# A change to a kernel

A Trainium2 kernel in raw Bass. Each change is traced through the code before it is run; then its result is given, and at the end why.

## The inputs

From the reference program:

~~~python
kernel_name = 'mk_decoder_preln_d1_seqx_r8_6ef2df'
~~~

The reference program's inputs, by name, type and shape:

~~~text
x: float32 [8, 256, 128]
ctx_1024: float32 [8, 1601, 128]
mask_Bx1x1xS2_ff0: float32 [8, 1, 1, 1601]
L0_attn_Wq: float32 [128, 128]
L0_attn_Wk: float32 [128, 128]
L0_attn_Wv: float32 [128, 128]
L0_attn_Wo: float32 [128, 128]
L0_attn_rel_emb: float32 [32, 16]
L0_xattn_cq_w: float32 [128, 128]
L0_xattn_cq_b: float32 [128]
L0_xattn_ck_w: float32 [128, 128]
L0_xattn_ck_b: float32 [128]
L0_xattn_cv_w: float32 [128, 128]
L0_xattn_cv_b: float32 [128]
L0_xattn_co_w: float32 [128, 128]
L0_xattn_co_b: float32 [128]
L0_xattn_co_g: float32 [128]
L0_xattn_co_be: float32 [128]
L0_xattn_sq_w: float32 [128, 128]
L0_xattn_sq_b: float32 [128]
L0_xattn_sk_w: float32 [128, 128]
L0_xattn_sk_b: float32 [128]
L0_xattn_sv_w: float32 [128, 128]
L0_xattn_sv_b: float32 [128]
L0_xattn_so_w: float32 [128, 128]
L0_xattn_so_b: float32 [128]
L0_xattn_so_g: float32 [128]
L0_xattn_so_be: float32 [128]
L0_xattn_fi_w: float32 [128, 512]
L0_xattn_fi_b: float32 [512]
L0_xattn_fo_w: float32 [512, 128]
L0_xattn_fo_b: float32 [128]
L0_xattn_fo_g: float32 [128]
L0_xattn_fo_be: float32 [128]
L0_ffn_w_gate: float32 [128, 8]
L0_ffn_w_gate_up: float32 [8, 128, 1024]
L0_ffn_w_down: float32 [8, 512, 128]
~~~

## The kernel

This version passes the check below. Parts that the changes do not touch are left out, as marked.

~~~python
import numpy as np
import concourse.bass as bass
from concourse import mybir
from contextlib import ExitStack
F32 = mybir.dt.float32
F32R = mybir.dt.float32r
BF16 = mybir.dt.bfloat16
U32 = mybir.dt.uint32
I32 = mybir.dt.int32
ALU = mybir.AluOpType
ACT = mybir.ActivationFunctionType
AX = mybir.AxisListType
B, S, D = 8, 256, 128
H, HD = 16, 8
NCTX = 1601
TOK = B * S
NT = TOK // 128
QT = S // 128
PAIRS = H // 2
TERMS_Q = (0, 0, 0, 1, 1, 2)
TERMS_K = (0, 1, 2, 0, 1, 0)
# ... lines 22 to 27 stand in the diff
FT = FF // 128
E = 8
RAWS = 4
SLOT_TILES = (2 * TOK + E * 127) // 128
EPS = 1e-5
NBUCKET = 32
NREL = 2 * S - 1
BW = S + 128
CTX_TILES = (NCTX + 127) // 128
LAST_BATCH = B - 1
MASK_COLS, MASK_REST = divmod(B * NCTX, 128)
# ... lines 39 to 43 left out
def head_selector():
    sel = np.zeros((128, 2, 2, 32), np.float32)
    for c in range(4):
        for parity in range(2):
            row = 2 * HD * parity + HD * (c % 2)
# ... lines 49 to 52 left out
class Build:
# ... lines 54 to 61 left out
    def sem(self, name, stack):
        self.names += 1
        if not self.sems:
            stack.callback(self.clear)
        self.sems.append(self.nc.alloc_semaphore(f"{name}_{self.names}"))
        return self.sems[-1]
# ... lines 68 to 71 left out
def allocate(k):
    nc = k.nc
    k.X = k.sb("X", [128, NT, D])
# ... lines 75 to 91 left out
    k.HALF = k.sb("HALF", [128, NT])
    k.BANK = [k.stack.enter_context(nc.psum_tensor(f"bank{i}", [128, 512], F32)) for i in range(8)]
# ... lines 94 to 98 left out
    k.dQ = [dram(f"q_parts{i}", [3, 2, HD, PAIRS, TOK], BF16) for i in range(3)]
    k.dK = [dram(f"k_parts{i}", [3, 2, HD, PAIRS, TOK], BF16) for i in range(3)]
    k.dC = dram("ctx_k_parts", [B, 3, 2, HD, PAIRS, NCTX], BF16)
    k.dX = dram("expert_tokens", [TOK, D], F32)
    k.dYS = dram("expert_rows", [2 * TOK + 128 * SLOT_TILES, D], F32)
    k.dMask = dram("mask_parts", [3, B * NCTX], BF16)
# ... lines 105 to 110 left out
def zeros(k, shape, ones=False):
    return bass.AP(tensor=k.ins["fills"].tensor, offset=int(ones) * (TOK // 2),
                   ap=[[0, n] for n in shape] + [[1, TOK // 2]])
def phase_setup(k):
    nc, I = k.nc, k.ins
    with ExitStack() as st:
# ... lines 117 to 125 left out
        mask = k.sb("mask", [128, MASK_COLS + MASK_REST], stack=st)
# ... lines 127 to 142 left out
                  bass.AP(tensor=I["mask"].tensor, offset=0, ap=[[MASK_COLS, 128], [1, MASK_COLS]])),
                 (mask[0:1, MASK_COLS:],
                  bass.AP(tensor=I["mask"].tensor, offset=128 * MASK_COLS, ap=[[MASK_REST, 1], [1, MASK_REST]])),
# ... lines 146 to 148 left out
        def _(sp):
            sp.wait_ge(mask_cleared, 1)
            for dst, src in loads:
                sp.dma_start(dst, src).then_inc(loaded, 16)
# ... lines 153 to 156 left out
            sp.dma_start(k.QP[ROW_MASK:ROW_MASK + 3, :, :, :].rearrange("r p s n -> r (p s) n").bitcast(F32),
                         zeros(k, [3, 2 * PAIRS], ones=True)).then_inc(stored, 16)
            sp.dma_start(k.KP[ROW_M:ROW_M + 3, :, :].bitcast(F32), zeros(k, [3, PAIRS], ones=True)).then_inc(stored, 16)
# ... lines 160 to 166 left out
        def _(pl):
            nc.gpsimd.memset(k.KP[96:128, :, :].bitcast(F32), 0.0).then_inc(cleared_pool, 1)
            pl.wait_ge(cleared_pool, 1)
            nc.gpsimd.memset(k.QP[:, 6:, :, :].bitcast(F32), 0.0).then_inc(cleared_pool, 1)
        @block.vector
        def _(v):
            nc.vector.memset(mask[:, MASK_COLS:], 0.0).then_inc(mask_cleared, 1)
            nc.vector.memset(k.HALF[:, :], -0.5)
            nc.vector.memset(k.QP[:, 0:6, :, :].bitcast(F32), 0.0).then_inc(cleared_v, 1)
# ... lines 176 to 195 left out
            for i in range(4):
                src = k.RING[2][:, 128 * i:128 * (i + 1)]
# ... lines 198 to 206 left out
        def _(pe):
# ... lines 208 to 217 left out
def phase_norm(k, src, dst, then_transpose=True):
    nc = k.nc
    with ExitStack() as st:
# ... lines 221 to 226 left out
        NG = NT // 4
        block = st.enter_context(nc.Block())
        @block.vector
        def _(v):
            def statistics(g):
                for t in range(4 * g, 4 * g + 4):
                    nc.vector.bn_stats(k.STAT[:, t, :], src[:, t, :]).then_inc(stats, 1)
# ... lines 234 to 251 left out
        def _(pl):
            for g in range(NG):
                four = slice(4 * g, 4 * g + 4)
                pl.wait_ge(eps_added, g + 1)
                nc.gpsimd.tensor_tensor(k.RSTD[:, four], k.RSTD[:, four], k.HALF[:, four], ALU.pow).then_inc(rstd, 1)
        @block.tensor
        def _(pe):
# ... lines 259 to 264 left out
        def _(act):
# ... lines 266 to 268 left out
def split_parts(eng, ns, sem, base, parts, x):
    ns.tensor_copy(parts[0], x).then_inc(sem, 1)
    eng.wait_ge(sem, base + 1)
    split_lower(eng, ns, sem, base + 1, parts, x)
def split_lower(eng, ns, sem, base, parts, x):
    ns.tensor_tensor(x, x, parts[0], ALU.subtract).then_inc(sem, 1)
    eng.wait_ge(sem, base + 1)
    ns.tensor_copy(parts[1], x).then_inc(sem, 1)
    eng.wait_ge(sem, base + 2)
    ns.tensor_tensor(parts[2], x, parts[1], ALU.subtract).then_inc(sem, 1)
def load_queries(k, sp, n, c, sem):
    dQ, tokens = k.dQ[n].ap().rearrange("a s d p n -> (a s d) p n"), slice(512 * c, 512 * (c + 1))
    for t, part in enumerate(TERMS_Q):
# ... lines 282 to 287 stand in the diff
        sp.dma_start(k.KP[r:r + TROWS * parts, :, tokens], dK[0:TROWS * parts, :, tokens]).then_inc(sem, 16)
def phase_projections(k, name, bq, bk, bv):
    nc = k.nc
    wq, n = WQ[name], {"A": 0, "S": 2}[name]
    items = [(what, c) for c in range(4) for what in "qk"]
    owner = [int(i in (2, 5)) for i in range(len(items))]
    turn = [owner[:i + 1].count(owner[i]) for i in range(len(items))]
    with ExitStack() as st:
        xf = k.sb("xf", [128, 4, 512], stack=st)
        parts = k.sb("parts", [128, 2, 3, TOK], BF16, stack=st)
# ... lines 298 to 305 left out
        def _(pe):
            for i, (what, c) in enumerate(items):
# ... lines 308 to 318 left out
        def _(act):
# ... lines 320 to 343 left out
        def _(v):
# ... lines 345 to 353 left out
        def _(pl):
# ... lines 355 to 357 left out
        def _(sp):
            made = 0
            if name == "S":
                sp.dma_start(k.QP[ROW_M:ROW_M + 3, :, :, :].rearrange("r p s n -> r (p s) n").bitcast(F32),
                         zeros(k, [3, 2 * PAIRS])).then_inc(stored, 16)
                made += 1
                sp.dma_start(k.KP[ROW_MASK:ROW_MASK + 3, :, :].bitcast(F32), zeros(k, [3, PAIRS])).then_inc(stored, 16)
# ... lines 365 to 376 left out
            sp.wait_ge(first_in, 16 * (len(K_RUNS) + 2 * len(TERMS_Q)))
NTILES = CTX_TILES
def batch_of(g):
    return divmod(g, PAIRS)
# ... lines 381 to 401 left out
def root(k, pl, g, eps_added, rstd):
    four = slice(4 * g, 4 * g + 4)
    pl.wait_ge(eps_added, g + 1)
    k.nc.gpsimd.tensor_tensor(k.RSTD[:, four], k.RSTD[:, four], k.HALF[:, four], ALU.pow).then_inc(rstd, 1)
def phase_self(k, name):
# ... lines 407 to 410 left out
    GRAIN, PM, SCORE = [k.BANK[0], k.BANK[1], k.PX], k.BANK[2], k.BANK[3:6]
# ... lines 412 to 426 left out
    turns = []
# ... lines 428 to 431 left out
    with ExitStack() as st:
# ... lines 433 to 437 left out
            y = k.sb("PT", [128, 4, 2 * S], stack=st)
# ... lines 439 to 441 left out
        PT = [xt[:, i, :] for i in range(4)] + [y[:, i, :] for i in range(4)]
        OT = more + [own[:, :]]
        MG = k.sb("MG", [128, 3, 2, 2, QT], stack=st)
        MN = k.sb("MN", [128, 3, 2, 2, QT], stack=st)
        MP = k.sb("MP", [128, 3, 8, 3], BF16, stack=st)
# ... lines 447 to 450 left out
        def sem(n):
            return k.sem(n, st)
        grain_made, grain_read, neg_ready, max_split = (sem(n) for n in
                                                        ("grain_made", "grain_read", "neg_ready", "max_split"))
        m_turned, m_rows, s_ready, exp_done = sem("m_turned"), sem("m_rows"), sem("s_ready"), sem("exp_done")
        pv_done, o_read, sums_turned = sem("pv_done"), sem("o_read"), sem("sums_turned")
        rec_done, sums_done = sem("rec_done"), sem("sums_done")
        qk_in = [sem(f"qk_in{c}") for c in range(4)]
        psum_cleared, zero_made = sem("psum_cleared"), sem("zero_made")
        bias_in = [sem(f"bias_in{p}") for p in range(PAIRS)] if bias else None
# ... lines 461 to 463 left out
        def copy_maxima(copy, eng, u):
            b, p = batch_of(2 * u)
            eng.wait_ge(m_turned, u + 1)
            copy(k.QP[ROW_M:ROW_M + 3, p:p + 2, :, b * S:(b + 1) * S],
                 PM[:, :].bitcast(BF16)[ROW_M:ROW_M + 3, :].rearrange("r (j s n) -> r j s n", j=2, s=2)
                 ).then_inc(m_rows, 1)
        @block.tensor
        def _(pe):
            def take_bank(what, n):
                if turn[what, n] >= 3:
                    old, m = turns[turn[what, n] - 3]
                    if old == "g":
                        pe.wait_ge(grain_read, m + 1)
                    else:
                        pe.wait_ge(sums_done, m + 1)
                return grain_bank(what, n)
            def grain(u, i):
                n = 4 * u + i
                b, p = batch_of(2 * u + i // 2)
                bank = take_bank("g", n)
                if b > 0 and b % 2 == 0 and p == 0 and i == 0:
                    pe.wait_ge(qk_in[b // 2], QK_LOADS)
                for qt in range(QT):
                    last = nc.tensor.matmul(bank[:, S * qt:S * (qt + 1)],
                                            k.QP[:, p, i % 2, b * S + 128 * qt:b * S + 128 * (qt + 1)],
                                            k.KP[:, p, b * S:(b + 1) * S], start=True, stop=True)
                last.then_inc(grain_made, 1)
            def scores(u, i):
                n, t = 4 * u + i, i % 2
                b, p = batch_of(2 * u + i // 2)
                if bias and b == 0 and t == 0:
                    pe.wait_ge(bias_in[p], 32)
                if i == 0:
                    pe.wait_ge(m_rows, u + 1)
                if n >= 3:
                    pe.wait_ge(exp_done, n - 2)
                bank = SCORE[n % 3]
                a = b * S + 128 * t
                last = nc.tensor.matmul(bank[:, :], k.KP[:, p, a:a + 128], k.QP[:, p, :, b * S:(b + 1) * S],
                                        start=True, stop=not bias)
                for part in range(2 if bias else 0):
                    last = nc.tensor.matmul(bank[:, :], k.FLIP[:, :],
                                            k.U[:, part, 2 * p:2 * p + 2, 128 - 128 * t:128 - 128 * t + S].bitcast(F32R),
                                            start=False, stop=(part == 1))
                last.then_inc(s_ready, 1)
            def values(u, i):
# ... lines 510 to 524 left out
            def max_rows(u, i):
                pe.wait_ge(max_split, 4 * (u + 1))
                if u > 0:
                    pe.wait_ge(m_rows, u)
# ... lines 529 to 533 left out
            def batch_sums(b, i):
                pe.wait_ge(o_read, PER_BATCH * (b + 1))
                head_sums(k, take_bank("c", b), ot, b).then_inc(sums_turned, 1)
            run(pe_plan, {"s": scores, "g": grain, "m": max_rows, "v": values, "c": batch_sums})
        @block.scalar
        def _(act):
            def exponentials(u, i):
                n = 4 * u + i
                act.wait_ge(s_ready, n + 1)
                if u >= 2:
                    act.wait_ge(pv_done, u - 1)
                nc.scalar.activation(PT[n % 8], SCORE[n % 3][:, :], ACT.Exp).then_inc(exp_done, 1)
            def read_sums(u, i):
# ... lines 547 to 549 left out
                nc.scalar.copy(OT[u % NO], k.PO[:, :]).then_inc(o_read, 1)
# ... lines 551 to 555 left out
        def _(v):
            nc.vector.memset(k.PO[:, :], 0.0).then_inc(psum_cleared, 1)
            def maxima(u, i):
                n, j, s = 4 * u + i, i // 2, i % 2
                p = (2 * u + j) % PAIRS
                if bias and u < PER_BATCH and s == 0:
                    v.wait_ge(bias_in[p], 32)
                if i == 0 and u >= 3:
                    if bias:
                        v.wait_ge(neg_ready, u - 2)
                    else:
                        v.wait_ge(max_split, 4 * (u - 2))
                if bias and n >= 2:
                    v.wait_ge(grain_read, n - 1)
                v.wait_ge(grain_made, n + 1)
                bank = grain_bank("g", n)
                if bias:
                    nc.vector.memset(TOUCH[0:1, n % 2:n % 2 + 1], 0.0)
                    for q in range(QT):
                        last = nc.vector.tensor_tensor_reduce(
                            out=JUNK[:, 2 * (n % 2) + q, :], in0=bank[:, S * q:S * (q + 1)],
                            in1=k.U[:, 0, 2 * p + s, 128 * q:128 * q + S][:, ::-1], scale=1.0, scalar=-3.0e38,
                            op0=ALU.add, op1=ALU.max, accum_out=MG[:, u % 3, j, s, q:q + 1])
                    last.then_inc(grain_read, 1)
                else:
                    nc.vector.tensor_reduce(MN[:, u % 3, j, s, :], bank[:, :].rearrange("p (q n) -> p q n", q=QT),
                                            AX.X, ALU.max, negate=True).then_inc(grain_read, 1)
# ... lines 583 to 588 left out
            def divide(b, i):
                bank = grain_bank("c", b)
# ... lines 591 to 593 left out
                nc.vector.reciprocal(REC, bank[:, S:2 * S]).then_inc(rec_done, 1)
# ... lines 595 to 604 left out
        def _(pl):
            nc.gpsimd.memset(ZERO[:, :], 0.0).then_inc(zero_made, 1)
            pl.wait_ge(zero_made, 1)
            def copy(out, x):
                return nc.gpsimd.tensor_tensor(out, x, ZERO[:, :].broadcast_to(list(x.shape)), ALU.add)
            def split_maxima(u, i):
# ... lines 611 to 617 left out
                parts = [MP[:, u % 3, :, a] for a in range(3)]
                copy(parts[0], x).then_inc(max_split, 1)
                pl.wait_ge(max_split, 4 * u + 1)
                nc.gpsimd.tensor_tensor(x, x, parts[0], ALU.subtract).then_inc(max_split, 1)
                pl.wait_ge(max_split, 4 * u + 2)
                copy(parts[1], x).then_inc(max_split, 1)
                pl.wait_ge(max_split, 4 * u + 3)
                nc.gpsimd.tensor_tensor(parts[2], x, parts[1], ALU.subtract).then_inc(max_split, 1)
            run(pool_plan, {"split": split_maxima})
        @block.sync
        def _(sp):
            if bias:
                for h in range(H):
                    src = bass.AP(tensor=k.dU.ap().tensor, offset=h * NREL, ap=[[1, 128], [H * NREL, 2], [1, BW]])
                    sp.dma_start(k.U[:, :, h, :], src).then_inc(bias_in[h // 2], 16)
            for c in range(1, 4):
                load_keys(k, sp, which, c, qk_in[c])
                load_queries(k, sp, which, c, qk_in[c])
V_BURSTS = (range(0, 4), range(4, 8), range(8, NTILES))
def cross_plan(p):
    T, G, LEAD = NTILES, 16, 3
    what, i = ("T", "T", "K", "K", "V", "V", None, None)[p], 2 * (p % 2)
    rounds = [(what, i, 0), (what, i + 1, 0)] if what else []
    bursts = {tiles[-1]: i for i, tiles in enumerate(V_BURSTS)}
# ... lines 642 to 648 stand in the diff
            if bursts[j] == 0 and p == 0:
                plan.append(("c", 0, 0))
# ... lines 651 to 663 stand in the diff
    return plan
def cross_steps(actions, plan=cross_plan):
    for step in range(-2, B * PAIRS + 1):
        b, p = divmod(step, PAIRS)
        for what, i, ahead in plan(p):
            if what not in actions:
                continue
            if what in ("T", "K", "V"):
                if 0 <= b < LAST_BATCH:
                    actions[what](b + 1, i)
            elif what == "c":
                if b > 0:
# ... lines 676 to 684 stand in the diff
    T, N, G = NTILES, NCTX, 16
# ... lines 686 to 692 stand in the diff
    GRAIN, RING = k.BANK[0:4], [k.BANK[4], k.BANK[5], k.PX]
    NG = len(GRAIN)
    TURNS = cross_ring()
    turn = {x: n for n, x in enumerate(TURNS)}
# ... lines 697 to 704 stand in the diff
        xt = k.XT[:, :].rearrange("p (r n) -> p r n", r=4)
        PT = [own[:, i, :] for i in range(NP - 2)] + [xt[:, 2, :], xt[:, 3, :]]
        KF = xt[:, 0:2, :]
        OT = k.sb("OT", [128, NO, S], stack=st)
        MG = k.sb("MG", [128, 4, 4, 4], stack=st)
        MN = k.sb("MN", [128, 4, 4], stack=st)
        MP = k.sb("MP", [128, 4, 4, 3], BF16, stack=st)
        REC = k.sb("REC", [128, S], stack=st)
        ZERO = k.sb("ZERO", [128, 1], stack=st)
        CN = k.sb("CN", [128, T, D], stack=st)
        CT = k.sb("CT", [128, T * 128], stack=st)
        KPARTS = k.sb("KPARTS", [128, 3, N], BF16, stack=st)
# ... lines 717 to 719 left out
        def sem(n):
            return k.sem(n, st)
        m_ready, m_read = sem("m_ready"), sem("m_read")
        neg_ready, max_split, m_turned, m_rows = sem("neg_ready"), sem("max_split"), sem("m_turned"), sem("m_rows")
        s_ready, exp_done, pv_done = sem("s_ready"), sem("exp_done"), sem("pv_done")
        o_read, sums_turned, rec_done, sums_done = sem("o_read"), sem("sums_turned"), sem("rec_done"), sem("sums_done")
        qk_in = [sem(f"qk_in{c}") for c in range(4)]
        vp_set, zero_made, psum_cleared = sem("vp_set"), sem("zero_made"), sem("psum_cleared")
        ctx_in, ctx_turned, ctx_t_taken = sem("ctx_in"), sem("ctx_turned"), sem("ctx_t_taken")
        k_made, k_taken, k_split, k_stored = sem("k_made"), sem("k_taken"), sem("k_split"), sem("k_stored")
# ... lines 730 to 736 stand in the diff
        kp_in = [sem(f"kp_in{p}") for p in range(PAIRS)]
        block = st.enter_context(nc.Block())
        @block.tensor
        def _(pe):
            def take_bank(what, unit, i):
                n = turn[what, unit, i]
                if n >= 3:
                    old, a, j = TURNS[n - 3]
                    if old == "s":
                        pe.wait_ge(exp_done, T * a + j + 1)
                    elif old == "m":
                        pe.wait_ge(m_rows, a + 1)
                    elif old == "c":
                        pe.wait_ge(sums_done, a + 1)
                    elif old == "T":
                        pe.wait_ge(ctx_t_taken, 4 * a + j + 1)
                    elif old == "K":
                        pe.wait_ge(k_taken, 4 * a + j + 1)
# ... lines 755 to 782 stand in the diff
                if i == 0:
                    if g > 0:
                        pe.wait_ge(o_read, g)
                    if p == 0:
# ... lines 787 to 805 stand in the diff
                pe.wait_ge(o_read, PAIRS * (b + 1))
                head_sums(k, take_bank("c", b, i), lambda g: OT[:, g % NO, :], b).then_inc(sums_turned, 1)
            def turn_context(b, i):
                if i == 0:
                    pe.wait_ge(ctx_in, 32 * (b + 1))
                bank = take_bank("T", b, i)
                for j, t in enumerate(fours[i]):
                    m = rows[t]
                    last = nc.tensor.transpose(bank[:, 128 * j:128 * j + m], CN[0:m, t, :], k.ID[0:m, 0:m])
                last.then_inc(ctx_turned, 1)
            def make_keys(b, i):
                if i == 0:
                    pe.wait_ge(ctx_t_taken, 4 * (b + 1))
                bank = take_bank("K", b, i)
                a, w = chunks[i]
                nc.tensor.matmul(bank[:, 0:w], k.WQK[:, WQ["C"] + 1, :], CT[:, a:a + w],
                                 start=True, stop=True).then_inc(k_made, 1)
            def make_values(b, i):
                bank = take_bank("V", b, i)
                for j, t in enumerate(fours[i]):
                    m = rows[t]
# ... lines 827 to 861 left out
            make_queries(1)
            make_keys(0, 3)
            for g in range(2, 4):
                turn_normed(g)
                make_queries(g)
            for i in range(4):
                make_values(0, i)
            cross_steps({"s": scores, "g": grain, "v": values, "m": max_rows, "c": batch_sums,
                         "T": turn_context, "K": make_keys, "V": make_values})
        @block.scalar
        def _(act):
            def exponentials(g, t):
                n = T * g + t
                act.wait_ge(s_ready, n + 1)
                if n >= NP:
                    old, tile = divmod(n - NP, T)
                    act.wait_ge(pv_done, NV * old + burst_of[tile] + 1)
                nc.scalar.activation(PT[n % NP][0:rows[t], :], bank_of("s", g, t)[0:rows[t], :],
                                     ACT.Exp).then_inc(exp_done, 1)
# ... lines 881 to 889 stand in the diff
                    act.wait_ge(sums_turned, (g - NO) // PAIRS + 1)
                nc.scalar.copy(OT[:, g % NO, :], k.PO[:, 0:S]).then_inc(o_read, 1)
            def take_turned(b, i):
                act.wait_ge(ctx_turned, 4 * b + i + 1)
                w = min(512, N - 512 * i)
                nc.scalar.copy(CT[:, 512 * i:512 * i + w], bank_of("T", b, i)[:, 0:w]).then_inc(ctx_t_taken, 1)
            def take_keys(b, i):
# ... lines 897 to 899 left out
                a, w = chunks[i]
                nc.scalar.activation(KF[:, i % 2, 0:w], bank_of("K", b, i)[:, 0:w], ACT.Identity,
                                     bias=k.COLS[:, COL["ck"]:COL["ck"] + 1]).then_inc(k_taken, 1)
            def take_first_keys(i):
# ... lines 904 to 906 left out
                a, w = chunks[i]
                for out in (KF0[:, i % 2, 0:w], KPARTS[:, 0, a:a + w]):
                    last = nc.scalar.activation(out, bank_of("K", 0, i)[:, 0:w], ACT.Identity,
                                                bias=k.COLS[:, COL["ck"]:COL["ck"] + 1])
                last.then_inc(k_taken, 1)
            def take_normed(g):
                act.wait_ge(y_turned, g + 1)
                nc.scalar.copy(k.XT[:, 512 * g:512 * (g + 1)], GRAIN[g][:, :]).then_inc(x_taken, 1)
            def take_queries(g):
                act.wait_ge(q_made, g + 1)
                for out in (QF[:, g, :], QPARTS[:, 0, 512 * g:512 * (g + 1)]):
                    last = nc.scalar.activation(out, GRAIN[g][:, :], ACT.Identity, scale=SCALE,
                                                bias=k.COLS[:, 8 + COL["cq"]:9 + COL["cq"]])
                last.then_inc(q_taken, 1)
            for i in range(4):
                take_turned(0, i)
# ... lines 923 to 929 left out
            take_first_keys(3)
            for g in range(2, 4):
                take_normed(g)
                take_queries(g)
# ... lines 934 to 951 stand in the diff
                    v.wait_ge(max_split, 4 * (g - 3))
                nc.vector.tensor_reduce(MN[:, g % 4, :], MG[:, g % 4, :, :], AX.X, ALU.max,
                                        negate=True).then_inc(neg_ready, 1)
            def divide(b, i):
                bank = bank_of("c", b, i)
                v.wait_ge(sums_turned, b + 1)
                nc.vector.reciprocal(REC[:, :], bank[:, S:2 * S]).then_inc(rec_done, 1)
                v.wait_ge(rec_done, b + 1)
                nc.vector.tensor_tensor(k.CAT[:, b * S:(b + 1) * S], bank[:, 0:S], REC[:, :],
                                        ALU.mult).then_inc(sums_done, 1)
            def take_values(b, i):
                bank = bank_of("V", b, i)
                v.wait_ge(v_made, 4 * b + i + 1)
                if i == 0 and b >= 2:
                    v.wait_ge(pv_done, NV * PAIRS * (b - 1))
                for j, t in enumerate(fours[i]):
                    m = rows[t]
                    last = nc.vector.tensor_tensor(VP[b % 2][0:m, t, :, 0:HD],
                                                   bank[0:m, 128 * j:128 * (j + 1)].rearrange("p (h d) -> p h d", h=H),
# ... lines 971 to 1002 left out
            v.wait_ge(late_in, 48)
# ... lines 1004 to 1007 left out
        def _(pl):
            nc.gpsimd.memset(ZERO[:, :], 0.0).then_inc(zero_made, 1)
            pl.wait_ge(zero_made, 1)
            def copy(out, x):
                return nc.gpsimd.tensor_tensor(out, x, ZERO[:, :].broadcast_to(list(x.shape)), ALU.add)
            def split_maxima(g, i):
# ... lines 1014 to 1016 left out
                x, parts = MN[:, g % 4, :], [MP[:, g % 4, :, a] for a in range(3)]
                copy(parts[0], x).then_inc(max_split, 1)
                pl.wait_ge(max_split, 4 * g + 1)
                nc.gpsimd.tensor_tensor(x, x, parts[0], ALU.subtract).then_inc(max_split, 1)
                pl.wait_ge(max_split, 4 * g + 2)
                copy(parts[1], x).then_inc(max_split, 1)
                pl.wait_ge(max_split, 4 * g + 3)
                nc.gpsimd.tensor_tensor(parts[2], x, parts[1], ALU.subtract).then_inc(max_split, 1)
            def split_keys(b, i):
# ... lines 1026 to 1030 left out
                x, parts = KF[:, i % 2, 0:w], [KPARTS[:, j, a:a + w] for j in range(3)]
                copy(parts[0], x).then_inc(k_split, 1)
                pl.wait_ge(k_split, done + 1)
                nc.gpsimd.tensor_tensor(x, x, parts[0], ALU.subtract).then_inc(k_split, 1)
                pl.wait_ge(k_split, done + 2)
                copy(parts[1], x).then_inc(k_split, 1)
                pl.wait_ge(k_split, done + 3)
                nc.gpsimd.tensor_tensor(parts[2], x, parts[1], ALU.subtract).then_inc(k_split, 1)
            def split_first_keys(i):
                a, w = chunks[i]
# ... lines 1041 to 1050 left out
            root(k, pl, 2, eps_added, rstd)
            nc.gpsimd.memset(VP[1][:, :, :, :], 1.0).then_inc(vp_set, 1)
            split_first_keys(2)
            root(k, pl, 3, eps_added, rstd)
            split_first_keys(3)
# ... lines 1056 to 1061 stand in the diff
            dC = k.dC.ap().rearrange("b a s d p n -> (b a s d) p n")
            full = NCTX // 128
            per_batch = 3 * TROWS
            def load_context(b):
                sp.dma_start(CN[:, 0:full, :], ctx[bass.ds(b * NCTX, full * 128), :]
                             .rearrange("(t p) d -> p t d", p=128)).then_inc(ctx_in, 16)
                sp.dma_start(CN[0:rows[full], full, :],
                             ctx[bass.ds(b * NCTX + full * 128, rows[full]), :]).then_inc(ctx_in, 16)
            def store_parts(b):
                if b == 0:
                    sp.wait_ge(k_first, 6)
                    sp.wait_ge(k_rest, 6)
                else:
                    sp.wait_ge(k_split, 16 * b)
                for a in range(3):
                    sp.dma_start(dC[bass.ds(b * per_batch + TROWS * a, TROWS), :, :].rearrange("r p n -> (r p) n"),
# ... lines 1078 to 1094 stand in the diff
            sp.wait_ge(q_split[0], 3)
            store_queries(0)
# ... lines 1097 to 1103 stand in the diff
            sp.wait_ge(q_split[0], 6)
            store_queries(1)
            for c in range(2, 4):
                sp.wait_ge(q_split[1], 3 * (c - 1))
                store_queries(c)
            for p in range(3, PAIRS):
# ... lines 1110 to 1116 stand in the diff
                    load_context(b + 2)
                store_parts(b + 1)
                for p in range(PAIRS):
                    sp.wait_ge(s_ready, T * (PAIRS * b + p + 1))
                    load_keys(b + 1, p)
def phase_output(k, o_weight, o_bias, residual, gain, beta, ffn=False, late=False):
    nc = k.nc
    with ExitStack() as st:
# ... lines 1125 to 1130 left out
        NG = NT // 4
        first_in = k.sem("first_in", st)
        block = st.enter_context(nc.Block())
        if ffn:
            @block.sync
            def _(sp):
# ... lines 1137 to 1141 left out
        if late:
            @block.sync
            def _(sp):
# ... lines 1145 to 1150 left out
        def _(pe):
# ... lines 1152 to 1186 left out
        def _(act):
# ... lines 1188 to 1200 left out
        def _(v):
            def join(g):
# ... lines 1203 to 1205 left out
                if gain is None:
                    nc.vector.tensor_tensor(k.X[:, four, :], ps, residual[:, four, :], ALU.add).then_inc(added, 1)
# ... lines 1208 to 1235 left out
            if ffn:
                v.wait_ge(done, NG)
                nc.vector.tensor_tensor(k.X[:, :, :], k.X[:, :, :], k.Y[:, :, :], ALU.add)
        @block.gpsimd
        def _(pl):
# ... lines 1241 to 1247 left out
            for g in range(NG):
                four = slice(4 * g, 4 * g + 4)
                pl.wait_ge(eps_added, g + 1)
                nc.gpsimd.tensor_tensor(k.RSTD[:, four], k.RSTD[:, four], k.HALF[:, four], ALU.pow).then_inc(rstd, 1)
# ... lines 1252 to 1265 left out
def phase_experts(k):
    nc = k.nc
    with ExitStack() as st:
# ... lines 1269 to 1322 left out
        G_BANK, U_BANK, Y_BANK = k.RING[0:2], k.RING[2:4], k.RING[6:8]
# ... lines 1324 to 1339 left out
        def _(sp):
# ... lines 1341 to 1346 left out
            rows = k.dYS.ap()[0:2 * TOK, :].rearrange("(t p c) d -> p t c d", p=128, c=2)
            for c in range(4):
                sp.dma_start(YF[:, 4 * c:4 * c + 4, :, :], rows[:, 4 * c:4 * c + 4, :, :]).then_inc(y_in[c], 16)
            out = k.out.rearrange("b (q p) d -> p (b q) d", p=128)
            for c in range(4):
                sp.wait_ge(added, c + 1)
                sp.dma_start(out[:, 4 * c:4 * c + 4, :], k.X[:, 4 * c:4 * c + 4, :]).then_inc(out_done, 16)
            sp.wait_ge(out_done, 64)
        @block.tensor
        def _(pe):
# ... lines 1357 to 1400 left out
            def down_products(j, e):
# ... lines 1402 to 1404 left out
                bank = Y_BANK[j % 2]
# ... lines 1406 to 1428 left out
        def _(act):
# ... lines 1430 to 1438 left out
            for c in range(2):
                half = slice(NT * c, NT * (c + 1))
# ... lines 1441 to 1470 left out
        def _(v):
# ... lines 1472 to 1476 left out
            V = nc.vector
# ... lines 1478 to 1586 left out
        def _(pl):
# ... lines 1588 to 1631 left out
            k.KP = k.sb("KP", [128, PAIRS, TOK], BF16, stack=st)
            k.QP = k.sb("QP", [128, PAIRS, 2, TOK], BF16, stack=st)
# ... lines 1634 to 1684 left out
~~~

## The check

Each version is built for the chip and then run in the instruction-level simulator with its race detector on. The run must end, and the outputs must be finite and agree with the reference within bounds. A version can fail by a data race, a semaphore race, a deadlock, NaN or inf, wrong values, a read of memory that it has not written, or a refusal by the build. The simulator fills memory that was never written with NaN and refuses most reads of bytes that still belong to an earlier tile.

## Change 1, to the kernel above

~~~diff
--- before.py
+++ after.py
@@ -22,6 +22,10 @@
 TROWS = 2 * HD
 ROW_M, ROW_MASK = TROWS * len(TERMS_Q), TROWS * len(TERMS_Q) + 3
 K_RUNS = ((0, 3), (3 * TROWS, 2), (5 * TROWS, 1))
+HALF, USED = 64, 54
+HALF_M, HALF_MASK = 32, 35
+HALF_Q = ((0, 0, 3), (24, 2, 1), (38, 1, 2))
+HALF_K = ((0, 0, 3), (24, 0, 1), (38, 0, 2))
 ONES = float(np.array([0x3F803F80], np.uint32).view(np.float32)[0])
 SCALE = float(HD) ** -0.5
 FF = 512
@@ -282,6 +286,13 @@
         for s in range(2):
             r, src = TROWS * t + HD * s, TROWS * part + HD * s
             sp.dma_start(k.QP[r:r + HD, :, s, tokens], dQ[src:src + HD, :, tokens]).then_inc(sem, 16)
+def load_half_queries(k, sp, n, c, sem):
+    for s in range(2):
+        for row, part, count in HALF_Q:
+            r = HALF * s + row
+            src = bass.AP(tensor=k.dQ[n].ap().tensor, offset=(2 * part + s) * HD * PAIRS * TOK + 512 * c,
+                          ap=[[0, count], [PAIRS * TOK, HD], [TOK, PAIRS], [1, 512]])
+            sp.dma_start(k.QP[r:r + HD * count, :, 0, 512 * c:512 * (c + 1)], src).then_inc(sem, 16)
 def load_keys(k, sp, n, c, sem):
     dK, tokens = k.dK[n].ap().rearrange("a s d p n -> (a s d) p n"), slice(512 * c, 512 * (c + 1))
     for r, parts in K_RUNS:
@@ -642,7 +653,8 @@
     plan = []
     for j in range(T):
         t = j + LEAD
-        plan.append(("s", t % T, t // T))
+        if t % T % 2 == 0:
+            plan.append(("s", t % T, t // T))
         if j in (2, 5) and rounds:
             plan.append(rounds[j // 4])
         if j in bursts:
@@ -651,13 +663,13 @@
             if bursts[j] == 1:
                 plan.append(("m", 0, 1))
             plan.append(("v", bursts[j], 0))
-        plan += [("g", g, 2) for g in range(G * j // T, G * (j + 1) // T)]
+        plan += [("g", 2 * g, 2) for g in range(G // 2 * j // T, G // 2 * (j + 1) // T)]
     return plan + [("o", 0, 0), ("neg", 0, 2), ("split", 0, 2)]
 def vector_plan(p):
     plan = []
     for item in cross_plan(p):
         if item[0] in ("V", "c"):
-            at = [i for i, x in enumerate(plan) if x[0] == "g"][-2:]
+            at = [i for i, x in enumerate(plan) if x[0] == "g"][-1:]
             plan.insert(at[0] if at else len(plan), item)
         else:
             plan.append(item)
@@ -676,9 +688,12 @@
                     actions[what](b - 1, i)
             elif 0 <= step + ahead < B * PAIRS:
                 actions[what](step + ahead, i)
+def pieces_of(i):
+    return (i, i + 1) if i < NTILES - 1 else (i,)
 def cross_ring():
     turns = [(what, 0, i) for what in "TKV" for i in range(4)]
-    cross_steps({what: lambda unit, i, what=what: turns.append((what, unit, i)) for what in "smcTKV"})
+    cross_steps({what: lambda unit, i, what=what: turns.append((what, unit, i)) for what in "mcTKV"} |
+                {"s": lambda unit, i: turns.extend(("s", unit, n) for n in pieces_of(i))})
     return turns
 def phase_cross(k):
     nc = k.nc
@@ -686,7 +701,7 @@
     rows = [min(128, N - 128 * t) for t in range(T)]
     CW = (NCTX + 3) // 4
     chunks = [(c * CW, min(CW, N - c * CW)) for c in range(4)]
-    grains = [(s, qt, a, w) for s in range(2) for qt in range(QT) for a, w in chunks]
+    grains = [(s, qt, u, a, w) for qt in range(QT) for u, (a, w) in enumerate(chunks) for s in range(2)]
     NV = len(V_BURSTS)
     burst_of = {t: i for i, tiles in enumerate(V_BURSTS) for t in tiles}
     NP, NO = 8, 10
@@ -697,8 +712,8 @@
     def bank_of(what, unit, i):
         return RING[turn[what, unit, i] % 3]
     fours = [list(range(t, min(t + 4, T))) for t in range(0, T, 4)]
-    LOADS = 16 * (len(K_RUNS) + 1)
-    Q_LOADS = 16 * 2 * len(TERMS_Q)
+    LOADS = 16 * 2 * (len(HALF_K) + 1)
+    Q_LOADS = 16 * 2 * len(HALF_Q)
     with ExitStack() as st:
         VP = [k.sb(f"VP{i}", [128, T, H, HD + 1], stack=st) for i in range(2)]
         own = k.sb("PT", [128, NP - 2, 2 * S], stack=st)
@@ -730,7 +745,7 @@
         v_made, v_taken = sem("v_made"), sem("v_taken")
         k_first, q_made, q_taken, q_stored = sem("k_first"), sem("q_made"), sem("q_taken"), sem("q_stored")
         q_split = [sem("q_split_first"), sem("q_split_rest")]
-        maxima_zero, late_in = sem("maxima_zero"), sem("late_in")
+        rows_set, late_in = sem("rows_set"), sem("late_in")
         k_rest, projected, added, stats, meanvar = (sem(n) for n in ("k_rest", "projected", "added", "stats", "meanvar"))
         eps_added, rstd, normed, y_turned, x_taken = (sem(n) for n in
                                                       ("eps_added", "rstd", "normed", "y_turned", "x_taken"))
@@ -755,28 +770,38 @@
                     else:
                         pe.wait_ge(v_taken, 4 * a + j + 1)
                 return RING[n % 3]
-            def grain(g, u):
-                n = G * g + u
+            def grain(g, first):
+                n = G * g + first
                 b, p = batch_of(g)
-                s, qt, a, w = grains[u]
                 if n >= NG:
-                    pe.wait_ge(m_read, n - NG + 1)
+                    pe.wait_ge(m_read, n - NG + 2)
                 if n == 0:
-                    pe.wait_ge(maxima_zero, 16)
+                    pe.wait_ge(rows_set, 80)
                     pe.wait_ge(q_taken, 4)
-                if p == 0 and u == 0 and b % 2 == 0:
+                if p == 0 and first == 0 and b % 2 == 0:
                     pe.wait_ge(qk_in[b // 2], Q_LOADS)
-                if u == 0:
+                if first == 0:
                     pe.wait_ge(kp_in[p], LOADS * (b + 1))
-                nc.tensor.matmul(GRAIN[n % NG][:, 0:w], k.QP[:, p, s, b * S + 128 * qt:b * S + 128 * (qt + 1)],
-                                 k.KP[:, p, a:a + w], start=True, stop=True).then_inc(m_ready, 1)
-            def scores(g, t):
+                for u in (first, first + 1):
+                    s, qt, _, a, w = grains[u]
+                    half = slice(HALF * s, HALF * s + USED)
+                    nc.tensor.matmul(GRAIN[(G * g + u) % NG][:, 0:w],
+                                     k.QP[half, p, 0, b * S + 128 * qt:b * S + 128 * (qt + 1)],
+                                     k.KP[half, p, a:a + w], start=True, stop=True).then_inc(m_ready, 1)
+            def scores(g, i):
                 b, p = batch_of(g)
-                if t == 0:
+                if i == 0:
                     pe.wait_ge(m_rows, g + 1)
-                bank = take_bank("s", g, t)
-                nc.tensor.matmul(bank[0:rows[t], :], k.KP[:, p, 128 * t:128 * t + rows[t]],
-                                 k.QP[:, p, :, b * S:(b + 1) * S], start=True, stop=True).then_inc(s_ready, 1)
+                banks = [take_bank("s", g, n) for n in pieces_of(i)]
+                for j in range(len(banks)):
+                    for s in range(2):
+                        half, t = slice(HALF * s, HALF * s + USED), i + j
+                        bank, at = (banks[s], j) if i < T - 1 else (banks[0], s)
+                        last = nc.tensor.matmul(bank[0:rows[t], S * at:S * (at + 1)],
+                                                k.KP[half, p, 128 * t:128 * t + rows[t]],
+                                                k.QP[half, p, 0, b * S:(b + 1) * S], start=True, stop=True)
+                        if j == len(banks) - 1 and (i < T - 1 or s == 1):
+                            last.then_inc(s_ready, 1)
             def values(g, i):
                 b, p = batch_of(g)
                 pe.wait_ge(exp_done, T * g + V_BURSTS[i][-1] + 1)
@@ -787,19 +812,21 @@
                         pe.wait_ge(v_taken, 4 * (b + 1))
                 for t in V_BURSTS[i]:
                     for s in range(2):
+                        n, at = (t - t % 2 + s, t % 2) if t < T - 1 else (t, s)
                         spans = [(t % 2, 0, S)] if t < T - 1 else [(0, 0, S // 2), (1, S // 2, S // 2)]
                         for half, q, w in spans:
                             c = 2 * half + s
                             last = nc.tensor.matmul(k.PO[32 * c:32 * c + HD + 1, q:q + w],
                                                     VP[b % 2][0:rows[t], t, 2 * p + s, :],
-                                                    PT[(T * g + t) % NP][0:rows[t], S * s + q:S * s + q + w],
+                                                    PT[(T * g + n) % NP][0:rows[t], S * at + q:S * at + q + w],
                                                     start=(t < 2), stop=(t >= T - 3), skip_group_check=True)
                 last.then_inc(pv_done, 1)
             def max_rows(g, i):
                 pe.wait_ge(max_split, 4 * (g + 1))
                 out = take_bank("m", g, i)[:, :].bitcast(BF16)
                 for j in range(4):
-                    last = nc.tensor.transpose(out[ROW_M:ROW_M + 3, 128 * j:128 * (j + 1)], MP[:, g % 4, j, :],
+                    r = HALF * (j // 2) + HALF_M
+                    last = nc.tensor.transpose(out[r:r + 3, 128 * (j % 2):128 * (j % 2 + 1)], MP[:, g % 4, j, :],
                                                k.IDB[:, :])
                 last.then_inc(m_turned, 1)
             def batch_sums(b, i):
@@ -881,9 +908,11 @@
             def place_maxima(g, i):
                 b, p = batch_of(g)
                 act.wait_ge(m_turned, g + 1)
-                nc.scalar.copy(k.QP[ROW_M:ROW_M + 3, p, :, b * S:(b + 1) * S],
-                               bank_of("m", g, i)[:, :].bitcast(BF16)[ROW_M:ROW_M + 3, 0:2 * S]
-                               .rearrange("r (s n) -> r s n", s=2)).then_inc(m_rows, 1)
+                for s in range(2):
+                    half_m = slice(HALF * s + HALF_M, HALF * s + HALF_M + 3)
+                    last = nc.scalar.copy(k.QP[half_m, p, 0, b * S:(b + 1) * S],
+                                          bank_of("m", g, i)[:, :].bitcast(BF16)[half_m, 0:S])
+                last.then_inc(m_rows, 1)
             def read_sums(g, i):
                 act.wait_ge(pv_done, NV * (g + 1))
                 if g >= NO:
@@ -934,18 +963,22 @@
             act.wait_ge(q_stored, 16 * 4)
             act.wait_ge(k_first, 6)
             act.wait_ge(k_rest, 6)
-            cross_steps({"s": exponentials, "m": place_maxima, "o": read_sums, "T": take_turned, "K": take_keys})
+            def piece_exponentials(g, i):
+                for n in pieces_of(i):
+                    exponentials(g, n)
+            cross_steps({"s": piece_exponentials, "m": place_maxima, "o": read_sums, "T": take_turned, "K": take_keys})
         @block.vector
         def _(v):
             nc.vector.memset(k.PO[:, :], 0.0).then_inc(psum_cleared, 1)
-            def maxima(g, u):
-                n = G * g + u
-                s, qt, a, w = grains[u]
-                if u == 0 and g >= 4:
+            def maxima(g, first):
+                if first == 0 and g >= 4:
                     v.wait_ge(neg_ready, g - 3)
-                v.wait_ge(m_ready, n + 1)
-                nc.vector.tensor_reduce(MG[:, g % 4, 2 * s + qt, u % 4:u % 4 + 1], GRAIN[n % NG][:, 0:w],
-                                        AX.X, ALU.max).then_inc(m_read, 1)
+                for u in (first, first + 1):
+                    n = G * g + u
+                    s, qt, chunk, a, w = grains[u]
+                    v.wait_ge(m_ready, n + 1)
+                    nc.vector.tensor_reduce(MG[:, g % 4, 2 * s + qt, chunk:chunk + 1], GRAIN[n % NG][:, 0:w],
+                                            AX.X, ALU.max).then_inc(m_read, 1)
             def negate(g, i):
                 v.wait_ge(m_read, G * (g + 1))
                 if g >= 4:
@@ -1056,6 +1089,9 @@
             split_queries(2)
             split_queries(3)
             cross_steps({"split": split_maxima, "K": split_keys})
+            for g in range(B * PAIRS - PAIRS, B * PAIRS):
+                pl.wait_ge(s_ready, T * (g + 1))
+                nc.gpsimd.memset(k.QP[:, g % PAIRS, 0, :], 0.0)
         @block.sync
         def _(sp):
             ctx = k.ins["ctx"].rearrange("b n d -> (b n) d")
@@ -1078,17 +1114,25 @@
                                  KPARTS[:, a, :]).then_inc(k_stored, 16)
                 sp.wait_ge(k_stored, 48 * (b + 1))
             def load_keys(b, p):
-                for r, parts in K_RUNS:
-                    sp.dma_start(k.KP[r:r + TROWS * parts, p, 0:N],
-                                 dC[bass.ds(b * per_batch, TROWS * parts), p, :]).then_inc(kp_in[p], 16)
-                sp.dma_start(k.KP[ROW_MASK:ROW_MASK + 3, p, 0:N],
-                             k.dMask.ap()[:, bass.ds(b * NCTX, NCTX)]).then_inc(kp_in[p], 16)
+                for s in range(2):
+                    for row, part, count in HALF_K:
+                        r = HALF * s + row
+                        sp.dma_start(k.KP[r:r + HD * count, p, 0:N],
+                                     k.dC.ap()[b, part:part + count, s, :, p, :]).then_inc(kp_in[p], 16)
+                    r = HALF * s + HALF_MASK
+                    sp.dma_start(k.KP[r:r + 3, p, 0:N],
+                                 k.dMask.ap()[:, bass.ds(b * NCTX, NCTX)]).then_inc(kp_in[p], 16)
             def store_queries(c):
                 sp.dma_start(k.dQ[1].ap().rearrange("a s d p n -> (s d p) a n")[:, :, 512 * c:512 * (c + 1)],
                              QPARTS[:, :, 512 * c:512 * (c + 1)]).then_inc(q_stored, 16)
             load_context(0)
-            sp.dma_start(k.QP[ROW_M:ROW_M + 3, :, :, :].rearrange("r p s n -> r (p s) n").bitcast(F32),
-                         zeros(k, [3, 2 * PAIRS])).then_inc(maxima_zero, 16)
+            for s in range(2):
+                m, mask = HALF * s + HALF_M, HALF * s + HALF_MASK
+                sp.dma_start(k.QP[m:m + 3, :, 0, :].bitcast(F32), zeros(k, [3, PAIRS])).then_inc(rows_set, 16)
+                if s == 0:
+                    sp.dma_start(k.QP[mask:mask + 3, :, 0, :].bitcast(F32),
+                                 zeros(k, [3, PAIRS], ones=True)).then_inc(rows_set, 16)
+                sp.dma_start(k.KP[m:m + 3, :, :].bitcast(F32), zeros(k, [3, PAIRS], ones=True)).then_inc(rows_set, 16)
             sp.dma_start(k.ROWS, k.ins["row_vectors"].unsqueeze(0).broadcast_to([128, len(ROW), D])).then_inc(late_in, 16)
             sp.dma_start(k.FI, k.ins["fi_w"]).then_inc(late_in, 16)
             sp.dma_start(k.FO, k.ins["fo_w"].rearrange("(f p) n -> p f n", p=128)).then_inc(late_in, 16)
@@ -1097,7 +1141,7 @@
             sp.wait_ge(ctx_turned, 4)
             load_context(1)
             sp.wait_ge(q_stored, 16)
-            load_queries(k, sp, 1, 0, qk_in[0])
+            load_half_queries(k, sp, 1, 0, qk_in[0])
             store_parts(0)
             for p in range(3):
                 load_keys(0, p)
@@ -1110,7 +1154,7 @@
                 load_keys(0, p)
             sp.wait_ge(q_stored, 16 * 4)
             for c in range(1, 4):
-                load_queries(k, sp, 1, c, qk_in[c])
+                load_half_queries(k, sp, 1, c, qk_in[c])
             for b in range(LAST_BATCH):
                 sp.wait_ge(ctx_turned, 4 * (b + 2))
                 if b + 2 < B:
~~~

### Trace

1. The hunks in order.
- Constants: halves of 64 partitions with 54 used; row tables `HALF_Q` and `HALF_K`.
- `load_half_queries`: six DMAs into QP slot 0.
- `cross_plan`: scores only at even tiles, grains in pairs. `vector_plan`: `[-1:]`.
- `cross_ring`: one ring turn per score piece. `grains` is reordered to qt, chunk, s.
- `LOADS`, `Q_LOADS`, `rows_set` (80).
- PE: `grain`, `scores`, `values`, `max_rows`. ACT: `place_maxima`, `piece_exponentials`. DVE: `maxima`. Pool: closing memsets of QP slot 0.
- SP: `load_keys`, row fills, calls to the new loader.

2. Do the six products survive? Q rows 0..23 hold part 0 three times, 24..31 part 2, 38..53 part 1 twice. K rows 0..23 hold parts 0, 1, 2, 24..31 part 0, 38..53 parts 0 and 1. That gives q0k0, q0k1, q0k2, q2k0, q1k0, q1k1, the same set as `TERMS_Q`/`TERMS_K`. Offset `(2 * part + s) * HD * PAIRS * TOK` matches `[3, 2, HD, PAIRS, TOK]`. The arithmetic holds.

3. Who writes rows 32..37 and 96..101? For s=0, DMAs fill QP 32..34 (zeros), QP 35..37 (ones) and KP 32..34 (ones). For s=1 they fill QP 96..98 and KP 96..98. QP 99..101 has no new DMA, but `ROW_MASK` is 16*6+3 = 99 and setup wrote ones there. `load_keys` writes KP 35..37 and 99..101. Five DMAs make 80, equal to `pe.wait_ge(rows_set, 80)`. All 54 rows of each half are written.

4. Could the early KP fill hit a tile overlaid on KP? The passing code keeps KP 96..98 as ones from setup and shows no rewrite in cross, so a 128-partition scratch over KP would already have broken it. No such overlay fits the printed lines.

5. Load counts. Keys: two halves times (3 + 1) DMAs = 8, and LOADS = 16*2*4 = 128. Queries: 2*3 = 6, Q_LOADS = 96. Both agree. The source of `load_half_queries` has shape [3, 8, 8, 512] against destination [24, 8, 512], and the key source is [3, 8, N] against [24, N]. Element counts agree, and the partition walk on the SBUF side remains dim 0. Whether the builder accepts unequal shapes is not shown; the Trainium skill does not say.

6. Grains. First trip: first=0 gives n=0,1 in banks 0,1, with s=0 and s=1. For n=4, `m_read >= 2` covers n=0 and n=1, the old users of banks 0 and 1. Last pair of a unit: first=14, qt=1, chunk 3. `MG[..., 2 * s + qt, chunk]` receives all 16 entries. s=0 always uses even banks and s=1 odd ones, so back-to-back row halves never share a bank.

7. Scores, i=4: banks for pieces 4 and 5. Order is j=0 s=0 to bank A cols 0:256, s=1 to bank B, then j=1 the same at 256:512. Increments fall on the two j=1 matmuls, A first. Per unit 6*2+1 = 13 = T increments. `values` reads piece `t - t % 2 + s` at column `S * (t % 2)`: tile 5, head 1 gives piece 5, column 256, which is what was written. Tile 12 gives piece 12, column S*s. The data mapping is right.

8. Can the ring or PT stall? Trip j=12 takes banks for pieces 2 and 3 of the next unit, then issues burst 2. The banks need exponentials of earlier pieces, the latest being piece 0 (n-8 is piece 5, burst 1, issued at j=7). The exponential of next piece 3 reuses the slot of piece 8 and waits for burst 2, which PE issues without needing it. Pairs never straddle bursts 0..3, 4..7, 8..12. In `vector_plan`, V precedes one grain pair; PE can reach V because the preceding pair has been read and four banks exist. No cycle appears.

9. Maxima rows. Transposes j=0,1 land in PSUM partitions 32..34 and j=2,3 in 96..98, columns 0:256 in bf16. ACT copies the same partitions to QP. These are column tiles with a full 128-row contraction, which may share a bank. `m_rows` rides the second ACT copy. ACT is strict FIFO.

10. Pool's closing memset clears slot 0 of pair p after `s_ready >= T * (g + 1)` for g = 56..63. All grains and scores of that pair precede this, and the place_maxima write precedes the scores. The later self phase then finds zeros in the other head's rows and in rows 102..127, against finite stale KP rows there.

11. Do row halves ever share a PSUM bank? A matmul on partitions 0..53 and one on 64..117 are different row tiles of the array. The Trainium skill's TensorE page says tiles on distinct row groups run concurrently, starting a few ns apart. The PSUM page says different row tiles cannot access one bank at the same time, that software must order them, and that the collision was measured.
For i=12, `bank, at = (banks[j-independent s], j) if i < T - 1 else (banks[0], s)` in effect picks `banks[0]` for both heads. rows[12] = 1601-1536 = 65, so s=0 writes partitions 0..64, cols 0:256, and s=1 writes partitions 0..64, cols 256:512 of that same bank, three quadrants in common. Is there a wait between? The loop body holds only the matmul; the sole increment is on s=1. Nothing orders them.

12. The quotation in step 11 is loose; the printed line is `bank, at = (banks[s], j) if i < T - 1 else (banks[0], s)`. The conclusion is the same. Queue order keeps completion in program order but does not stop overlap across row tiles. Each unit meets this at its piece 12, first in unit 0.

13. Weighing. Values, counts, slots and initialisation hold on the printed lines. Two risks remain: the unequal DMA shapes at build, with no printed rule against them, and the unordered pair of row-tile writes into one bank, certain in every unit and against a stated rule. The second carries the forecast: a PSUM bank conflict in piece 12 of the scores. The reservation is whether the detector models row-tile overlap; if it does not, the run should pass.

Verdict before the run: it fails with a data race (chance of passing: 40 in 100).

### Result

The version failed with a data race.

~~~text
PsumBankConflict: PSUM bank conflict (core 0): PE WRITE(bank5) and the earlier PE WRITE(bank5) both use PSUM bank 5, partitions 0-31, and nothing orders them: the earlier instruction is PE instruction #1498 and engine PE is only synchronized with PE instructions through #1482. PSUM collision: two Tensor Engine matmuls from different row tiles (stationary operands at SBUF partitions 0 and 64, tiling mode 64x128) write the same PSUM bank quadrant (partitions 0-64 and 0-64) without ordering. The PE array runs different row tiles of one tiling mode concurrently; on trn2 this is NRT error 1004 (PSUM_COLLISION) at 4 or more fp32 columns per matmul and silently wrong sums at 1-2 columns.
Prior Instruction I-4184 :  PE Matmult wait:S[exp_done_112]>=11 out=[dt.float32@bank5_set:[[512, 65], [1, 256]]] in=[dt.bfloat16@QP_18_set:[[32768, 54], [1, 256]], dt.bfloat16@KP_17_set+1536:[[16384, 54], [1, 65]]] start_tensor_calc=True stop_tensor_calc=True tile_size=(64, 128) tile_position=(0, 0) 
Current Instruction I-4185 :  PE Matmult out=[dt.float32@bank5_set+256:[[512, 65], [1, 256]]] in=[dt.bfloat16@QP_18_set+2097152:[[32768, 54], [1, 256]], dt.bfloat16@KP_17_set+1050112:[[16384, 54], [1, 65]]] start_tensor_calc=True stop_tensor_calc=True tile_size=(64, 128) tile_position=(64, 0)  update:S[s_ready_111]++1
~~~

## Trying a fix

Step 11 found this: PE I-4184 (`tile_position=(0, 0)`) and I-4185 (`(64, 0)`) are piece 12's two heads in bank5, partitions 0-64, with PE synchronized only through #1482. The repair makes the second head wait for the first's completion; other printed row-half pairs use separate banks.

~~~diff
--- before.py
+++ after.py
@@ -746,5 +746,5 @@
         k_first, q_made, q_taken, q_stored = sem("k_first"), sem("q_made"), sem("q_taken"), sem("q_stored")
         q_split = [sem("q_split_first"), sem("q_split_rest")]
-        rows_set, late_in = sem("rows_set"), sem("late_in")
+        rows_set, late_in, tail_done = sem("rows_set"), sem("late_in"), sem("tail_done")
         k_rest, projected, added, stats, meanvar = (sem(n) for n in ("k_rest", "projected", "added", "stats", "meanvar"))
         eps_added, rstd, normed, y_turned, x_taken = (sem(n) for n in
@@ -803,4 +803,7 @@
                         if j == len(banks) - 1 and (i < T - 1 or s == 1):
                             last.then_inc(s_ready, 1)
+                        elif i == T - 1:
+                            last.then_inc(tail_done, 1)
+                            pe.wait_ge(tail_done, g + 1)
             def values(g, i):
                 b, p = batch_of(g)
~~~

At `i == T - 1`, the head 0 matmul increments `tail_done` once per unit, and PE waits for `g + 1` before issuing head 1, so the two row tiles cannot overlap. The producer is already issued, so the wait cannot deadlock; `s_ready` still rises by 13 per unit. The cost is one semaphore. The first conflict came in unit 0, so a fault in later units or in the Pool memsets may still be hidden. Chance of passing: 83 in 100.

The patched version passed the check.

The pass confirms that waiting for `tail_done` between the two heads of piece 12 removes the conflict, and that no later unit or closing memset hid a second fault in the simulator; the patched version was not run on a chip. This cures the hazard. It gives up the overlap of those two products, and PE issues nothing else during the wait. Another piece's products could be issued between head 0 and the wait, at the cost of a changed plan; the wait before head 1 would stay.

## Why change 1 failed

The deciding rule comes from the Trainium skill's PSUM page: different row tiles may not write one bank and quadrant at the same time, and software has to order them. Disjoint columns do not help. Before the change one matmul contracted all 128 partitions of `k.KP` and `k.QP` for both heads, so there was a single row tile. A chip would be harmed: the page measured error 1004 at 4 or more fp32 columns.

The trace in hindsight. The forecast before the run was right, and step 11 decided it. Its quotation `banks[j-independent s]` is false; the code has `banks[s]`, and step 12 corrects that without changing the finding. The other counts hold on recount: `rows_set` 5 × 16 = 80, key loads 128, query loads 96, 13 increments of `s_ready` per unit. The failing run settles two doubts: the build took the unequal DMA shapes of step 5, and the detector does model the row-tile overlap doubted in step 13. Step 4, on overlays, and step 10, on the later self phase, rest partly on left-out lines; the pass of the patched version supports both in the simulator.

To carry over. When one full-height matmul is split into products on different partition halves, list the PSUM bank of every product, odd last tile included. Two row tiles of one tiling mode in one bank and quadrant need a semaphore wait or an explicit drain between them, even at disjoint columns.
